# A change to a kernel

A Trainium2 kernel in raw Bass. Each change is traced through the code before it is run; then its result is given, and at the end why.

## The inputs

From the reference program:

~~~python
kernel_name = 'mk_cond_resid_d4_seqx_r8_d8b294'
~~~

The reference program's inputs, by name, type and shape:

~~~text
x: float32 [8, 128, 128]
cond_8: float32 [8, 8]
L0_cond_W_base: float32 [128, 128]
L0_cond_b_base: float32 [128]
L0_cond_As: float32 [8, 16, 128]
L0_cond_Bs: float32 [8, 128, 16]
L1_cond_weight: float32 [8, 128, 128]
L1_cond_mask: float32 [128, 128]
L1_cond_bias: float32 [128]
L2_cond_skill_gate: float32 [8, 128, 512]
L2_cond_skill_up: float32 [8, 128, 512]
L2_cond_skill_down: float32 [8, 512, 128]
L2_cond_shared_gate: float32 [128, 512]
L2_cond_shared_up: float32 [128, 512]
L2_cond_shared_down: float32 [512, 128]
L3_cond_W_up: float32 [8, 256, 128]
L3_cond_b_up: float32 [8, 256]
L3_cond_W_gate: float32 [8, 256, 128]
L3_cond_b_gate: float32 [8, 256]
L3_cond_W_down: float32 [8, 128, 256]
L3_cond_b_down: float32 [8, 128]
~~~

## The kernel

This version passes the check below.

~~~python
import concourse.bass as bass
from concourse import mybir
from contextlib import ExitStack
B, S, C = 8, 128, 128
E = 8
R = 16
I = 512
H = 256
T = I // 128
HC = H // 128
OL = E * C // 128
OH = C // OL
HALF = B // 2
N = HALF * S
TOP_K = 2
SCALING = 32.0 / R
STOP_SCALE = 1.0 / 12
NSH = 2 * T
LOWEST = -3.0e38
HEAD = 2 * C + B
_WIDTHS = [B * E, C, C, 1, 1, (2 * HC + 1) * E]
REST_PARTS = [(sum(_WIDTHS[:n]), width) for n, width in enumerate(_WIDTHS)]
REST = sum(_WIDTHS)
MIX = OL * C
WARM = 8
def build(nc, x, head, rest_in, w1, shared, skill, layer3, out):
    fp32, fp32r, i32 = mybir.dt.float32, mybir.dt.float32r, mybir.dt.int32
    ALU, ACT, AX = mybir.AluOpType, mybir.ActivationFunctionType, mybir.AxisListType
    ctx = ExitStack()
    with ctx:
        ctx.enter_context(nc.allow_non_contiguous_dma(reason="columns of biases"))
        def sb(name, shape, dt=fp32):
            return ctx.enter_context(nc.sbuf_tensor(name, shape, dt))
        def sem(name):
            return ctx.enter_context(nc.semaphore(name))
        ident = sb("ident", [128, 128])
        rev = sb("rev", [128, E])
        m1 = sb("m1", [128, B])
        m2 = sb("m2", [128, B])
        eq = sb("eq", [128, B, E])
        val = sb("val", [128, B, E])
        rank = sb("rank", [128, TOP_K, B])
        hot1 = sb("hot1", [128, B, E])
        hot2 = sb("hot2", [128, B, E])
        rest = sb("rest", [128, B, E])
        chosen = sb("chosen", [128, B * TOP_K], i32)
        shifted = sb("shifted", [128, B, E])
        expo = sb("expo", [128, B, E])
        total = sb("total", [128, B])
        rtotal = sb("rtotal", [128, B])
        prob = sb("prob", [128, B, E])
        picked = sb("picked", [128, B, E])
        pk = sb("pk", [128, B, TOP_K])
        pksum = sb("pksum", [128, B])
        rpksum = sb("rpksum", [128, B])
        wnorm = sb("wnorm", [128, B, TOP_K])
        wpart = sb("wpart", [128, B, TOP_K])
        wsel = sb("wsel", [128, B * TOP_K])
        head_sb = sb("head_sb", [128, HEAD])
        a_sb, b_sb, wcol = head_sb[:, 0:C], head_sb[:, C:2 * C], head_sb[:, 2 * C:HEAD]
        rest_sb = sb("rest_sb", [128, REST])
        condb, base_t, mask_t, b0col, b1col, bias3 = (rest_sb[:, at:at + n] for at, n in REST_PARTS)
        bias_t = bias3.rearrange("p (n e) -> p n e", e=E)
        base_i = sb("base_i", [128, C])
        warm = sb("warm", [128, 128])
        w1_sb = sb("w1_sb", [128, MIX + B * OH])
        mix1 = w1_sb[:, MIX:MIX + B * OH]
        p1 = sb("p1", [C, B, C])
        b_mix = sb("b_mix", [128, B, C])
        p0 = sb("p0", [C, B, C])
        x_t = sb("x_t", [C, B * S])
        x1_t = sb("x1_t", [C, B * S])
        x2_t = sb("x2_t", [C, B * S])
        x2s = sb("x2s", [C, B * S])
        shared_sb = sb("shared_sb", [128, 3, I])
        shared_h, shared_l = sb("shared_h", [128, 3, I], fp32r), sb("shared_l", [128, 3, I], fp32r)
        x2_h, x2_l = sb("x2_h", [C, B * S], fp32r), sb("x2_l", [C, B * S], fp32r)
        hid_h, hid_l = sb("hid_h", [128, 3, N], fp32r), sb("hid_l", [128, 3, N], fp32r)
        pair_w = sb("pair_w", [128, 2 * TOP_K, 3, I])
        gelu = sb("gelu", [128, 2, N])
        hid = sb("hid", [128, 2, N])
        w3 = sb("w3", [128, 2, 3, H])
        bias_hot = sb("bias_hot", [128, 2 * HC + 1, B, E])
        bsel = sb("bsel", [128, 2 * HC + 1, B])
        x3_t = sb("x3_t", [C, 2, S])
        half3 = sb("half3", [128, HC, S])
        tanh3 = sb("tanh3", [128, HC, S])
        gate3 = sb("gate3", [128, HC, S])
        hid3 = sb("hid3", [128, HC, S])
        out_sb = sb("out_sb", [C, 2, S])
        bank = [ctx.enter_context(nc.psum_tensor(f"bank{n}", [128, 512], fp32)) for n in range(8)]
        g_ps, u_ps = bank[0:2], bank[2:4]
        shg_ps = [bank[0], bank[1], bank[6]]
        shu_ps = [bank[2], bank[3], bank[4]]
        acc_ps = bank[4]
        sh_acc = [bank[5], bank[7]]
        up3_ps = bank[7]
        head_in, rest_landed = sem("head_in"), sem("rest_landed")
        x_loaded = [sem("x_loaded0"), sem("x_loaded1")]
        w1_in = sem("w1_in")
        shared_in = [sem(f"shared_in{n}") for n in range(3)]
        sh_high, sh_low = sem("sh_high"), sem("sh_low")
        x2_high, x2_low, hid_high, hid_low = sem("x2_high"), sem("x2_low"), sem("hid_high"), sem("hid_low")
        pair_in = [sem(f"pair_in{n}") for n in range(2 * TOP_K)]
        w3_in = [sem(f"w3_in{n}") for n in range(2)]
        stored = [sem(f"stored{n}") for n in range(2)]
        pool_step = sem("pool_step")
        consts = sem("consts")
        base_ready = sem("base_ready")
        dve_step = sem("dve_step")
        routed, shifted_ready, expo_ready = sem("routed"), sem("shifted_ready"), sem("expo_ready")
        warm_ready = sem("warm_ready")
        b_mixed, p0_done, p0_ready = [sem(f"b_mixed{n}") for n in range(2)], sem("p0_done"), sem("p0_ready")
        p1_done, p1_ready = sem("p1_done"), sem("p1_ready")
        x1_done, x1_ready = sem("x1_done"), sem("x1_ready")
        x2_done, x2_ready = sem("x2_done"), sem("x2_ready")
        g_done, u_done, gelu_ready, hid_ready, down_done = (
            sem("g_done"), sem("u_done"), sem("gelu_ready"), sem("hid_ready"), sem("down_done"))
        x2s_ready = sem("x2s_ready")
        x3_ready = sem("x3_ready")
        up3_done, gate3_done, half3_ready, tanh3_ready, gate3_ready, hid3_ready = (
            sem("up3_done"), sem("gate3_done"), sem("half3_ready"), sem("tanh3_ready"), sem("gate3_ready"), sem("hid3_ready"))
        out_done, out_ready = sem("out_done"), sem("out_ready")
        def columns(b):
            return bass.DynSlice(b * S, S)
        def at_least(v, n):
            return not isinstance(v, int) or v >= n
        def is_last(b):
            return isinstance(b, int) and b == B - 1
        def out_bank(b):
            return bank[0] if is_last(b) else bank[6]
        def gate3_bank(b):
            return bank[1] if is_last(b) else bank[5]
        def fills(b, q):
            return (b - q) // 2 + 1
        block = ctx.enter_context(nc.Block())
        @block.sync
        def _(sp):
            sp.dma_start(x_t[:, 0:N], x[:, 0:N]).then_inc(x_loaded[0], 16)
            sp.dma_start(w1_sb[:, :], w1[:, :]).then_inc(w1_in, 16)
            sp.dma_start(shared_sb[:, 0, :], shared[:, 0, :]).then_inc(shared_in[0], 16)
            sp.dma_start(x_t[:, N:2 * N], x[:, N:2 * N]).then_inc(x_loaded[1], 16)
            for n in (1, 2):
                sp.dma_start(shared_sb[:, n, :], shared[:, n, :]).then_inc(shared_in[n], 16)
            sp.wait_ge(routed, 1)
            def load_pair(b, k, q, used=None):
                slot = TOP_K * q + k
                e = sp.value_load(chosen[0:1, bass.DynSlice(TOP_K * b + k, 1)], min_val=0, max_val=E - 1)
                if used is not None:
                    sp.wait_ge(down_done, used)
                sp.dma_start(pair_w[:, slot, :, :],
                             skill[bass.DynSlice(e, 1), :, :, :].rearrange("o p n i -> (o p) n i")).then_inc(pair_in[slot], 16)
            def load_w3(b, q, used=None):
                e = sp.value_load(chosen[0:1, bass.DynSlice(TOP_K * b, 1)], min_val=0, max_val=E - 1)
                if used is not None:
                    sp.wait_ge(out_done, used)
                sp.dma_start(w3[:, q, :, :], layer3[bass.DynSlice(e, 1), :, :, :].rearrange("o p n h -> (o p) n h")
                             ).then_inc(w3_in[q], 16)
            def store(b, q):
                sp.wait_ge(out_ready, b + 1)
                sp.dma_start(out[bass.DynSlice(b, 1), :, :].rearrange("o c s -> (o c) s"),
                             out_sb[:, q, :]).then_inc(stored[q], 16)
            def refill(b, q, first=True, second=True, before_last=True):
                if first:
                    load_pair(b + 1, 1, 1 - q, NSH + TOP_K * b)
                if before_last:
                    load_w3(b, q, b - 1)
                    store(b - 2, q)
                if second:
                    load_pair(b + 2, 0, q, NSH + TOP_K * b + 1)
            for b in range(2):
                for k in range(TOP_K):
                    load_pair(b, k, b)
                load_w3(b, b)
            refill(0, 0, first=False, before_last=False)
            refill(1, 1, before_last=False)
            with sp.Fori(1, B // 2 - 1) as j:
                for q in range(2):
                    refill(2 * j + q, q)
            refill(B - 2, 0, second=False)
            refill(B - 1, 1, first=False, second=False)
            store(B - 2, 0)
            store(B - 1, 1)
            for q in range(2):
                sp.wait_ge(stored[q], 16 * (B // 2))
        @block.gpsimd
        def _(pool):
            pool.memset(ident[:, :], 0.0).then_inc(pool_step, 1)
            pool.wait_ge(pool_step, 1)
            pool.affine_select(out=ident[:, :], in_=ident[:, :], compare_op=ALU.not_equal, fill=1.0, base=0,
                               pattern=[[-1, 128]], channel_multiplier=1).then_inc(consts, 1)
            pool.iota(rev[:, :], [[-1, E]], base=E, channel_multiplier=0,
                      allow_small_or_imprecise_dtypes=True).then_inc(consts, 1)
            pool.wait_ge(head_in, 16)
            pool.tensor_tensor(b_mix[:, HALF:B, :], b_sb.unsqueeze(1).broadcast_to([128, HALF, C]),
                               wcol[:, HALF:B].unsqueeze(2).broadcast_to([128, HALF, C]),
                               ALU.mult).then_inc(b_mixed[1], 1)
            for n in range(3):
                pool.wait_ge(sh_high, n + 1)
                pool.tensor_tensor(shared_l[:, n, :], shared_sb[:, n, :], shared_h[:, n, :].bitcast(fp32),
                                   ALU.subtract).then_inc(sh_low, 1)
            for k in range(NSH):
                pool.wait_ge(hid_high, k + 1)
                pool.tensor_tensor(hid_l[:, k % 3, :], hid[:, k % 2, :], hid_h[:, k % 3, :].bitcast(fp32),
                                   ALU.subtract).then_inc(hid_low, 1)
        @block.scalar
        def _(act):
            act.dma_start(head_sb[:, :], head[:, :]).then_inc(head_in, 16)
            act.dma_start(rest_sb[:, :], rest_in[:, :]).then_inc(rest_landed, 16)
            def round_shared(n):
                act.wait_ge(shared_in[n], 16)
                act.activation(shared_h[:, n, :], shared_sb[:, n, :], ACT.Copy).then_inc(sh_high, 1)
            def stream1(h):
                act.wait_ge(x1_done, h + 1)
                act.activation(x1_t[:, N * h:N * (h + 1)], bank[h][:, :], ACT.Identity, bias=b0col).then_inc(x1_ready, 1)
            act.wait_ge(shifted_ready, 1)
            act.activation(expo[:, :, :], shifted[:, :, :], ACT.Exp).then_inc(expo_ready, 1)
            round_shared(0)
            round_shared(1)
            act.wait_ge(rest_landed, 16)
            stream1(0)
            stream1(1)
            round_shared(2)
            act.preload_act_table(ACT.Gelu_apprx_tanh)
            def gelu_step(k, n, ps):
                act.wait_ge(g_done, k + 1)
                if at_least(k, 2):
                    act.wait_ge(hid_ready, k - 1)
                act.activation(gelu[:, n, :], ps[:, :], ACT.Gelu_apprx_tanh).then_inc(gelu_ready, 1)
            def tanh_step(b, parts=1):
                n = HC // parts
                for c in range(parts):
                    act.wait_ge(half3_ready, HC * b + n * (c + 1))
                    act.activation(tanh3[:, n * c:n * (c + 1), :], half3[:, n * c:n * (c + 1), :],
                                   ACT.Tanh).then_inc(tanh3_ready, 1)
            def batch(b, last=True):
                gelu_step(NSH + TOP_K * b, 0, g_ps[0])
                gelu_step(NSH + TOP_K * b + 1, 1, g_ps[1])
                if last:
                    tanh_step(b - 1)
            def round_hidden(k):
                act.wait_ge(hid_ready, k + 1)
                if k >= 3:
                    act.wait_ge(down_done, k - 2)
                act.activation(hid_h[:, k % 3, :], hid[:, k % 2, :], ACT.Copy).then_inc(hid_high, 1)
            gelu_step(0, 0, shg_ps[0])
            for k in range(1, NSH):
                gelu_step(k, k % 2, shg_ps[k % 3])
                round_hidden(k - 1)
            round_hidden(NSH - 1)
            batch(0, last=False)
            batch(1)
            with act.Fori(1, B // 2) as j:
                for q in range(2):
                    batch(2 * j + q)
            tanh_step(B - 1, parts=HC)
        @block.vector
        def _(dve):
            steps = [0]
            def then(ins):
                steps[0] += 1
                ins.then_inc(dve_step, 1)
                dve.wait_ge(dve_step, steps[0])
            def over_e(a):
                return a.unsqueeze(2).broadcast_to([128, B, E])
            def over_b(a):
                return a.unsqueeze(1).broadcast_to([128, B, a.shape[1]])
            dve.memset(warm[:, :], 0.0).then_inc(warm_ready, 1)
            cond3 = condb.rearrange("p (b e) -> p b e", e=E)
            dve.wait_ge(head_in, 16)
            dve.tensor_tensor(b_mix[:, 0:HALF, :], b_sb.unsqueeze(1).broadcast_to([128, HALF, C]),
                              wcol[:, 0:HALF].unsqueeze(2).broadcast_to([128, HALF, C]),
                              ALU.mult).then_inc(b_mixed[0], 1)
            dve.wait_ge(consts, 2)
            dve.wait_ge(rest_landed, 16)
            dve.tensor_tensor(base_i[:, :], base_t, ident[:, :], ALU.add).then_inc(base_ready, 1)
            then(dve.reduce_max(m1[:, :], cond3, axis=AX.X))
            dve.tensor_tensor(shifted[:, :, :], cond3, over_e(m1[:, :]), ALU.subtract).then_inc(shifted_ready, 1)
            def weights0(h):
                dve.wait_ge(p0_done, h + 1)
                dve.wait_ge(base_ready, 1)
                dve.scalar_tensor_tensor(p0[:, HALF * h:HALF * (h + 1), :], bank[3 + h][:, :].rearrange("c (b o) -> c b o", o=C),
                                         SCALING, base_i[:, :].unsqueeze(1).broadcast_to([C, HALF, C]),
                                         ALU.mult, ALU.add).then_inc(p0_ready, 1)
            def weights1(h):
                dve.wait_ge(p1_done, h + 1)
                ols = slice(h * (OL // 2), (h + 1) * (OL // 2))
                dve.tensor_tensor(
                    p1[:, :, :].rearrange("t b (ol oh) -> t ol b oh", oh=OH)[:, ols, :, :],
                    bank[5 + h][:, :].rearrange("t (ol b oh) -> t ol b oh", b=B, oh=OH),
                    mask_t.rearrange("t (ol oh) -> t ol oh", oh=OH)[:, ols, :].unsqueeze(2)
                    .broadcast_to([128, OL // 2, B, OH]), ALU.mult).then_inc(p1_ready, 1)
            def route_first():
                then(dve.tensor_tensor(eq[:, :, :], cond3, over_e(m1[:, :]), ALU.is_equal))
                then(dve.tensor_tensor(val[:, :, :], eq[:, :, :], over_b(rev[:, :]), ALU.mult))
                then(dve.reduce_max(rank[:, 0, :], val[:, :, :], axis=AX.X))
            def leave_first():
                then(dve.tensor_tensor(hot1[:, :, :], val[:, :, :], over_e(rank[:, 0, :]), ALU.is_equal))
                then(dve.scalar_tensor_tensor(rest[:, :, :], hot1[:, :, :], LOWEST, cond3, ALU.mult, ALU.add))
            def route_second():
                then(dve.reduce_max(m2[:, :], rest[:, :, :], axis=AX.X))
                then(dve.tensor_tensor(eq[:, :, :], rest[:, :, :], over_e(m2[:, :]), ALU.is_equal))
                then(dve.tensor_tensor(val[:, :, :], eq[:, :, :], over_b(rev[:, :]), ALU.mult))
                then(dve.reduce_max(rank[:, 1, :], val[:, :, :], axis=AX.X))
                dve.tensor_scalar(chosen[:, :].rearrange("p (b k) -> p k b", k=TOP_K), rank[:, :, :], -1.0, float(E),
                                  ALU.mult, ALU.add).then_inc(routed, 1)
            weights0(0)
            weights0(1)
            route_first()
            weights1(0)
            weights1(1)
            leave_first()
            route_second()
            def stream2(h):
                dve.wait_ge(x2_done, h + 1)
                dve.wait_ge(x1_ready, h + 1)
                for dst, done in ((x2_h, x2_high), (x2_t, x2_ready)):
                    dve.scalar_tensor_tensor(dst[:, N * h:N * (h + 1)], bank[3 + h][:, :], b1col,
                                             x1_t[:, N * h:N * (h + 1)], ALU.add, ALU.add).then_inc(done, 1)
            def stream2_rest(h):
                dve.wait_ge(x2_ready, h + 1)
                dve.tensor_tensor(x2_l[:, N * h:N * (h + 1)], x2_t[:, N * h:N * (h + 1)],
                                  x2_h[:, N * h:N * (h + 1)].bitcast(fp32), ALU.subtract).then_inc(x2_low, 1)
            stream2(0)
            stream2_rest(0)
            stream2(1)
            def softmax():
                then(dve.tensor_tensor(hot2[:, :, :], val[:, :, :], over_e(rank[:, 1, :]), ALU.is_equal))
                dve.wait_ge(expo_ready, 1)
                then(dve.reduce_sum(total[:, :], expo[:, :, :], axis=AX.X))
                then(dve.reciprocal(rtotal[:, :], total[:, :]))
                then(dve.tensor_tensor(prob[:, :, :], expo[:, :, :], over_e(rtotal[:, :]), ALU.mult))
            def chosen_probabilities():
                for k, hot in enumerate((hot1, hot2)):
                    then(dve.tensor_tensor(picked[:, :, :], prob[:, :, :], hot[:, :, :], ALU.mult))
                    then(dve.reduce_sum(pk[:, :, k], picked[:, :, :], axis=AX.X))
            def expert_weights():
                then(dve.reduce_sum(pksum[:, :], pk[:, :, :], axis=AX.X))
                then(dve.reciprocal(rpksum[:, :], pksum[:, :]))
                then(dve.tensor_tensor(wnorm[:, :, :], pk[:, :, :],
                                       rpksum[:, :].unsqueeze(2).broadcast_to([128, B, TOP_K]), ALU.mult))
                then(dve.tensor_scalar(wpart[:, :, :], wnorm[:, :, :], 1.0 - STOP_SCALE, None, ALU.mult))
                then(dve.scalar_tensor_tensor(wsel[:, :].rearrange("p (b k) -> p b k", k=TOP_K), wnorm[:, :, :],
                                              STOP_SCALE, wpart[:, :, :], ALU.mult, ALU.add))
            def bias_columns():
                n = 2 * HC + 1
                then(dve.tensor_tensor(bias_hot[:, :, :, :], bias_t.unsqueeze(2).broadcast_to([128, n, B, E]),
                                       hot1[:, :, :].unsqueeze(1).broadcast_to([128, n, B, E]), ALU.mult))
                then(dve.reduce_sum(bsel[:, :, :], bias_hot[:, :, :, :], axis=AX.X))
            def hidden(k, n, weight=None):
                dve.wait_ge(gelu_ready, k + 1)
                dve.wait_ge(u_done, k + 1)
                if isinstance(k, int) and 2 <= k < NSH + 2:
                    dve.wait_ge(hid_low, k - 1)
                elif at_least(k, 2):
                    dve.wait_ge(down_done, k - 1)
                if weight is None:
                    dve.tensor_tensor(hid[:, n, :], gelu[:, n, :], shu_ps[k % 3][:, :], ALU.mult).then_inc(hid_ready, 1)
                else:
                    dve.scalar_tensor_tensor(hid[:, n, :], gelu[:, n, :], wsel[:, bass.DynSlice(weight, 1)],
                                             u_ps[n][:, :], ALU.mult, ALU.mult).then_inc(hid_ready, 1)
            def add_shared(h):
                dve.wait_ge(down_done, T * (h + 1))
                dve.tensor_tensor(x2s[:, N * h:N * (h + 1)], sh_acc[h][:, :], x2_t[:, N * h:N * (h + 1)],
                                  ALU.add).then_inc(x2s_ready, 1)
            def residual(b, q):
                dve.wait_ge(down_done, NSH + TOP_K * (b + 1))
                if at_least(b, 2):
                    dve.wait_ge(out_ready, b - 1)
                dve.tensor_tensor(x3_t[:, q, :], acc_ps[:, 0:S], x2s[:, columns(b)], ALU.add).then_inc(x3_ready, 1)
            def result(b, q):
                dve.wait_ge(out_done, b + 1)
                dve.wait_ge(x3_ready, b + 1)
                if at_least(b, 2):
                    dve.wait_ge(stored[q], 16 * (fills(b, q) - 1))
                dve.scalar_tensor_tensor(out_sb[:, q, :], out_bank(b)[:, 0:S], bsel[:, 2 * HC, bass.DynSlice(b, 1)],
                                         x3_t[:, q, :], ALU.add, ALU.add).then_inc(out_ready, 1)
            def halve3(b):
                dve.wait_ge(up3_done, b + 1)
                if at_least(b, 1):
                    dve.wait_ge(tanh3_ready, b)
                for c in range(HC):
                    dve.tensor_scalar(half3[:, c, :], up3_ps[:, S * c:S * (c + 1)], bsel[:, c, bass.DynSlice(b, 1)], 0.5,
                                      ALU.add, ALU.mult).then_inc(half3_ready, 1)
            def gated3(b):
                dve.wait_ge(half3_ready, HC * (b + 1))
                dve.wait_ge(gate3_done, b + 1)
                for c in range(HC):
                    dve.scalar_tensor_tensor(gate3[:, c, :], gate3_bank(b)[:, S * c:S * (c + 1)],
                                             bsel[:, HC + c, bass.DynSlice(b, 1)], half3[:, c, :],
                                             ALU.add, ALU.mult).then_inc(gate3_ready, 1)
            def silu_gate3(b, parts=1):
                dve.wait_ge(gate3_ready, HC * (b + 1))
                if at_least(b, 1):
                    dve.wait_ge(out_done, b)
                n = HC // parts
                for c in range(parts):
                    dve.wait_ge(tanh3_ready, b + 1 + c)
                    dve.scalar_tensor_tensor(hid3[:, n * c:n * (c + 1), :], tanh3[:, n * c:n * (c + 1), :], 1.0,
                                             gate3[:, n * c:n * (c + 1), :], ALU.add, ALU.mult).then_inc(hid3_ready, 1)
            def batch(b, q, last=True, before_last=True):
                hidden(NSH + TOP_K * b, 0, TOP_K * b)
                if last:
                    residual(b - 1, 1 - q)
                if before_last:
                    result(b - 2, q)
                hidden(NSH + TOP_K * b + 1, 1, TOP_K * b + 1)
                if last:
                    halve3(b - 1)
                    gated3(b - 1)
                    silu_gate3(b - 1)
            between = {0: lambda: stream2_rest(1), 1: softmax, 2: chosen_probabilities, 3: expert_weights, 4: bias_columns,
                       5: lambda: add_shared(0)}
            for k in range(NSH):
                hidden(k, k % 2)
                if k in between:
                    between[k]()
            batch(0, 0, last=False, before_last=False)
            add_shared(1)
            batch(1, 1, before_last=False)
            with dve.Fori(1, B // 2 - 1) as j:
                for q in range(2):
                    batch(2 * j + q, q)
            batch(B - 2, 0)
            hidden(NSH + TOP_K * (B - 1), 0, TOP_K * (B - 1))
            residual(B - 2, 0)
            result(B - 3, 1)
            hidden(NSH + TOP_K * (B - 1) + 1, 1, TOP_K * (B - 1) + 1)
            halve3(B - 2)
            residual(B - 1, 1)
            gated3(B - 2)
            silu_gate3(B - 2)
            halve3(B - 1)
            gated3(B - 1)
            result(B - 2, 0)
            silu_gate3(B - 1, parts=HC)
            result(B - 1, 1)
        @block.tensor
        def _(pe):
            pe.wait_ge(warm_ready, 1)
            for _ in range(WARM):
                pe.matmul(bank[6][:, 0:128], warm[:, :], warm[:, :], start=True, stop=True)
            def mix0(h):
                pe.wait_ge(head_in, 16)
                pe.wait_ge(b_mixed[h], 1)
                pe.matmul(bank[3 + h][:, :], a_sb, b_mix[:, HALF * h:HALF * (h + 1), :].rearrange("p b o -> p (b o)"),
                          start=True, stop=True).then_inc(p0_done, 1)
            def mix1_part(h):
                pe.wait_ge(w1_in, 16)
                for a in range(h * (OL // 2), (h + 1) * (OL // 2)):
                    mm = pe.matmul(bank[5 + h][:, 128 * (a % (OL // 2)):128 * (a % (OL // 2) + 1)], w1_sb[:, C * a:C * (a + 1)],
                                   mix1, start=True, stop=True)
                mm.then_inc(p1_done, 1)
            def product0(h):
                pe.wait_ge(p0_ready, h + 1)
                pe.wait_ge(x_loaded[h], 16)
                for n in range(HALF):
                    b = HALF * h + n
                    mm = pe.matmul(bank[h][:, S * n:S * (n + 1)], p0[:, b, :], x_t[:, columns(b)], start=True, stop=True)
                mm.then_inc(x1_done, 1)
            def product1(h):
                pe.wait_ge(p1_ready, 2)
                pe.wait_ge(x1_ready, h + 1)
                for n in range(HALF):
                    b = HALF * h + n
                    mm = pe.matmul(bank[3 + h][:, S * n:S * (n + 1)], p1[:, b, :], x1_t[:, columns(b)],
                                   start=True, stop=True)
                mm.then_inc(x2_done, 1)
            mix0(0)
            mix0(1)
            mix1_part(0)
            mix1_part(1)
            product0(0)
            product0(1)
            product1(0)
            product1(1)
            shared_products = ((shg_ps, g_done), (shu_ps, u_done))
            def shared_high(k, m):
                h, t, n = k // T, k % T, k % 3
                ps, _ = shared_products[m]
                if k >= 3:
                    pe.wait_ge(hid_ready, k - 2)
                if k in (1, 2):
                    pe.wait_ge(x2_ready, k)
                if t == 0:
                    pe.wait_ge(x2_high, h + 1)
                if k == 0:
                    pe.wait_ge(sh_high, m + 1)
                    pe.wait_ge(sh_low, m + 1)
                high = x2_h[:, N * h:N * (h + 1)]
                pe.matmul(ps[n][:, :], shared_h[:, m, 128 * t:128 * (t + 1)], high, start=True, stop=False)
                pe.matmul(ps[n][:, :], shared_l[:, m, 128 * t:128 * (t + 1)], high, start=False, stop=False)
            def shared_low(k, m):
                h, t, n = k // T, k % T, k % 3
                ps, done = shared_products[m]
                if t == 0:
                    pe.wait_ge(x2_low, h + 1)
                pe.matmul(ps[n][:, :], shared_h[:, m, 128 * t:128 * (t + 1)], x2_l[:, N * h:N * (h + 1)], start=False, stop=True).then_inc(done, 1)
            def shared_down(k):
                h, t, n = k // T, k % T, k % 3
                if k == 0:
                    pe.wait_ge(sh_low, 3)
                pe.wait_ge(hid_high, k + 1)
                pe.matmul(sh_acc[h][:, :], shared_h[:, 2, C * t:C * (t + 1)], hid_h[:, n, :], start=(t == 0), stop=False)
                pe.matmul(sh_acc[h][:, :], shared_l[:, 2, C * t:C * (t + 1)], hid_h[:, n, :], start=False, stop=False)
                pe.wait_ge(hid_low, k + 1)
                pe.matmul(sh_acc[h][:, :], shared_h[:, 2, C * t:C * (t + 1)], hid_l[:, n, :], start=False, stop=(t == T - 1)
                          ).then_inc(down_done, 1)
            def gate_up(b, k, q):
                slot, step = TOP_K * q + k, NSH + TOP_K * b + k
                pe.wait_ge(pair_in[slot], 16 * fills(b, q))
                pe.wait_ge(hid_ready, step - 1)
                for n, (ps, done) in enumerate(((g_ps[k], g_done), (u_ps[k], u_done))):
                    for t in range(T):
                        mm = pe.matmul(ps[:, S * t:S * (t + 1)], pair_w[:, slot, n, 128 * t:128 * (t + 1)], x2_t[:, columns(b)],
                                       start=True, stop=True)
                    mm.then_inc(done, 1)
            def down(b, k, q):
                slot, step = TOP_K * q + k, NSH + TOP_K * b + k
                pe.wait_ge(hid_ready, step + 1)
                if k == 0 and at_least(b, 1):
                    pe.wait_ge(x3_ready, b)
                for t in range(T):
                    mm = pe.matmul(acc_ps[:, 0:S], pair_w[:, slot, 2, C * t:C * (t + 1)], hid[:, k, S * t:S * (t + 1)],
                                   start=(k == 0 and t == 0), stop=(k == TOP_K - 1 and t == T - 1))
                mm.then_inc(down_done, 1)
            def product3(b, q, n):
                pe.wait_ge(w3_in[q], 16 * fills(b, q))
                pe.wait_ge(x3_ready, b + 1)
                if not at_least(b, 1):
                    pe.wait_ge(x2s_ready, 2)
                elif n == 0 or not is_last(b):
                    pe.wait_ge((half3_ready, gate3_ready)[n], HC * b)
                ps, done = ((up3_ps, up3_done), (gate3_bank(b), gate3_done))[n]
                for c in range(HC):
                    mm = pe.matmul(ps[:, S * c:S * (c + 1)], w3[:, q, n, 128 * c:128 * (c + 1)],
                                   x3_t[:, q, :], start=True, stop=True)
                mm.then_inc(done, 1)
            def up_gate3(b, q):
                product3(b, q, 0)
                product3(b, q, 1)
            def down3(b, q, parts=1):
                if at_least(b, 1) and not is_last(b):
                    pe.wait_ge(out_ready, b)
                out_ps = out_bank(b)
                for c in range(HC):
                    if c % (HC // parts) == 0:
                        pe.wait_ge(hid3_ready, b + 1 + c * parts // HC)
                    mm = pe.matmul(out_ps[:, 0:S], w3[:, q, 2, C * c:C * (c + 1)], hid3[:, c, :],
                                   start=(c == 0), stop=(c == HC - 1))
                mm.then_inc(out_done, 1)
            def batch(b, q, last=True, before_last=True):
                gate_up(b, 0, q)
                if last:
                    down(b - 1, 1, 1 - q)
                if before_last:
                    down3(b - 2, q)
                gate_up(b, 1, q)
                if last:
                    up_gate3(b - 1, 1 - q)
                down(b, 0, q)
            shared_high(0, 0)
            shared_high(0, 1)
            shared_high(1, 0)
            shared_high(1, 1)
            shared_low(0, 0)
            shared_low(0, 1)
            shared_low(1, 0)
            shared_low(1, 1)
            for k in range(2, NSH):
                for part in (shared_high, shared_low):
                    for m in range(2):
                        part(k, m)
                if k >= 3:
                    shared_down(k - 3)
            gate_up(0, 0, 0)
            shared_down(NSH - 3)
            gate_up(0, 1, 0)
            shared_down(NSH - 2)
            shared_down(NSH - 1)
            down(0, 0, 0)
            batch(1, 1, before_last=False)
            with pe.Fori(1, B // 2 - 1) as j:
                for q in range(2):
                    batch(2 * j + q, q)
            batch(B - 2, 0)
            gate_up(B - 1, 0, 1)
            down(B - 2, 1, 0)
            down3(B - 3, 1)
            gate_up(B - 1, 1, 1)
            down(B - 1, 0, 1)
            product3(B - 2, 0, 0)
            down(B - 1, 1, 1)
            product3(B - 2, 0, 1)
            up_gate3(B - 1, 1)
            down3(B - 2, 0)
            down3(B - 1, 1, parts=HC)
def kernel(**inputs):
    import numpy as _np
    import concourse.bacc as _bacc
    from concourse import mybir as _mybir
    from concourse.bass_utils import run_bass_kernel_spmd as _run
    def of(name):
        return _np.asarray(inputs[name])
    def gated(gate, up, down):
        lead = gate.shape[:-2]
        down = _np.swapaxes(down.reshape(*lead, T, 128, C), -3, -2).reshape(*lead, 128, I)
        return _np.stack([gate, up, down], axis=-2)
    up3, gate3 = (_np.swapaxes(of(name), 1, 2) for name in ("L3_cond_W_up", "L3_cond_W_gate"))
    down3 = of("L3_cond_W_down").reshape(E, C, HC, 128).transpose(0, 3, 2, 1).reshape(E, 128, H)
    bias3 = _np.concatenate([of("L3_cond_b_up").reshape(E, HC, 128), of("L3_cond_b_gate").reshape(E, HC, 128),
                             of("L3_cond_b_down").reshape(E, 1, 128)], axis=1)
    cond = of("cond_8")
    mix1 = _np.zeros((E, OH, B, OH), cond.dtype)
    for j in range(OH):
        mix1[:, j, :, j] = cond.T
    arrays = {
        "in_x": of("x").transpose(2, 0, 1).reshape(C, B * S),
        "in_head": _np.concatenate([of("L0_cond_As").reshape(128, C), _np.swapaxes(of("L0_cond_Bs"), 1, 2).reshape(128, C),
                                    _np.repeat(cond.T, R, axis=0)], axis=1),
        "in_rest": _np.concatenate([
            _np.repeat(cond.reshape(1, B * E), 128, axis=0), of("L0_cond_W_base").T, of("L1_cond_mask").T,
            of("L0_cond_b_base").reshape(C, 1), of("L1_cond_bias").reshape(C, 1),
            bias3.transpose(2, 1, 0).reshape(128, -1)], axis=1),
        "in_w1": _np.concatenate([of("L1_cond_weight").reshape(E, OL, OH, C).transpose(0, 2, 1, 3).reshape(128, MIX),
                                  mix1.reshape(128, B * OH)], axis=1),
        "in_shared": gated(of("L2_cond_shared_gate"), of("L2_cond_shared_up"), of("L2_cond_shared_down")),
        "in_skill": gated(of("L2_cond_skill_gate"), of("L2_cond_skill_up"), of("L2_cond_skill_down")),
        "in_layer3": _np.stack([up3, gate3, down3], axis=2),
    }
    nc = _bacc.Bacc("TRN2", target_bir_lowering=False, num_devices=1)
    args = []
    for name, a in arrays.items():
        arrays[name] = _np.ascontiguousarray(a)
        args.append(nc.dram_tensor(name, a.shape, _mybir.dt.from_np(a.dtype), kind="ExternalInput").ap())
    args.append(nc.dram_tensor("out_x", (B, C, S), _mybir.dt.float32, kind="ExternalOutput").ap())
    build(nc, *args)
    return _np.swapaxes(_run(nc, [arrays], core_ids=[0]).results[0]["out_x"], 1, 2)
~~~

## The check

Each version is built for the chip and then run in the instruction-level simulator with its race detector on. The run must end, and the outputs must be finite and agree with the reference within bounds. A version can fail by a data race, a semaphore race, a deadlock, NaN or inf, wrong values, a read of memory that it has not written, or a refusal by the build. The simulator fills memory that was never written with NaN and refuses most reads of bytes that still belong to an earlier tile.

## Change 1, to the kernel above

~~~diff
--- before.py
+++ after.py
@@ -83,10 +83,11 @@
         bias_hot = sb("bias_hot", [128, 2 * HC + 1, B, E])
         bsel = sb("bsel", [128, 2 * HC + 1, B])
         x3_t = sb("x3_t", [C, 2, S])
-        half3 = sb("half3", [128, HC, S])
-        tanh3 = sb("tanh3", [128, HC, S])
-        gate3 = sb("gate3", [128, HC, S])
-        hid3 = sb("hid3", [128, HC, S])
+        bhalf = sb("bhalf", [128, HC, B])
+        half3 = sb("half3", [128, 2, HC, S])
+        tanh3 = sb("tanh3", [128, 2, HC, S])
+        gate3 = sb("gate3", [128, 2, HC, S])
+        hid3 = sb("hid3", [128, 2, HC, S])
         out_sb = sb("out_sb", [C, 2, S])
         bank = [ctx.enter_context(nc.psum_tensor(f"bank{n}", [128, 512], fp32)) for n in range(8)]
         g_ps, u_ps = bank[0:2], bank[2:4]
@@ -94,7 +95,6 @@
         shu_ps = [bank[2], bank[3], bank[4]]
         acc_ps = bank[4]
         sh_acc = [bank[5], bank[7]]
-        up3_ps = bank[7]
         head_in, rest_landed = sem("head_in"), sem("rest_landed")
         x_loaded = [sem("x_loaded0"), sem("x_loaded1")]
         w1_in = sem("w1_in")
@@ -118,6 +118,7 @@
             sem("g_done"), sem("u_done"), sem("gelu_ready"), sem("hid_ready"), sem("down_done"))
         x2s_ready = sem("x2s_ready")
         x3_ready = sem("x3_ready")
+        bhalf_ready = sem("bhalf_ready")
         up3_done, gate3_done, half3_ready, tanh3_ready, gate3_ready, hid3_ready = (
             sem("up3_done"), sem("gate3_done"), sem("half3_ready"), sem("tanh3_ready"), sem("gate3_ready"), sem("hid3_ready"))
         out_done, out_ready = sem("out_done"), sem("out_ready")
@@ -129,8 +130,10 @@
             return isinstance(b, int) and b == B - 1
         def out_bank(b):
             return bank[0] if is_last(b) else bank[6]
-        def gate3_bank(b):
-            return bank[1] if is_last(b) else bank[5]
+        def up3_ps(b, c):
+            return (bank[3], bank[2])[c] if is_last(b) else bank[7]
+        def gate3_ps(b, c):
+            return (bank[1], bank[4])[c] if is_last(b) else bank[5]
         def fills(b, q):
             return (b - q) // 2 + 1
         block = ctx.enter_context(nc.Block())
@@ -227,17 +230,20 @@
                 if at_least(k, 2):
                     act.wait_ge(hid_ready, k - 1)
                 act.activation(gelu[:, n, :], ps[:, :], ACT.Gelu_apprx_tanh).then_inc(gelu_ready, 1)
-            def tanh_step(b, parts=1):
-                n = HC // parts
-                for c in range(parts):
-                    act.wait_ge(half3_ready, HC * b + n * (c + 1))
-                    act.activation(tanh3[:, n * c:n * (c + 1), :], half3[:, n * c:n * (c + 1), :],
-                                   ACT.Tanh).then_inc(tanh3_ready, 1)
-            def batch(b, last=True):
+            def half_tanh3(b, q):
+                for c in range(HC):
+                    act.wait_ge(up3_done, HC * b + (c + 1 if is_last(b) else HC))
+                    if at_least(b, 2):
+                        act.wait_ge(gate3_ready, HC * (b - 1))
+                        act.wait_ge(hid3_ready, b - 1)
+                    ps, bias = up3_ps(b, c)[:, S * c:S * (c + 1)], bhalf[:, c, bass.DynSlice(b, 1)]
+                    act.activation(half3[:, q, c, :], ps, ACT.Identity, bias=bias, scale=0.5).then_inc(half3_ready, 1)
+                    act.activation(tanh3[:, q, c, :], ps, ACT.Tanh, bias=bias, scale=0.5).then_inc(tanh3_ready, 1)
+            def batch(b, q, last=True):
                 gelu_step(NSH + TOP_K * b, 0, g_ps[0])
                 gelu_step(NSH + TOP_K * b + 1, 1, g_ps[1])
                 if last:
-                    tanh_step(b - 1)
+                    half_tanh3(b - 1, 1 - q)
             def round_hidden(k):
                 act.wait_ge(hid_ready, k + 1)
                 if k >= 3:
@@ -248,12 +254,13 @@
                 gelu_step(k, k % 2, shg_ps[k % 3])
                 round_hidden(k - 1)
             round_hidden(NSH - 1)
-            batch(0, last=False)
-            batch(1)
+            batch(0, 0, last=False)
+            act.wait_ge(bhalf_ready, 1)
+            batch(1, 1)
             with act.Fori(1, B // 2) as j:
                 for q in range(2):
-                    batch(2 * j + q)
-            tanh_step(B - 1, parts=HC)
+                    batch(2 * j + q, q)
+            half_tanh3(B - 1, 1)
         @block.vector
         def _(dve):
             steps = [0]
@@ -347,6 +354,7 @@
                 then(dve.tensor_tensor(bias_hot[:, :, :, :], bias_t.unsqueeze(2).broadcast_to([128, n, B, E]),
                                        hot1[:, :, :].unsqueeze(1).broadcast_to([128, n, B, E]), ALU.mult))
                 then(dve.reduce_sum(bsel[:, :, :], bias_hot[:, :, :, :], axis=AX.X))
+                dve.tensor_scalar(bhalf[:, :, :], bsel[:, 0:HC, :], 0.5, None, ALU.mult).then_inc(bhalf_ready, 1)
             def hidden(k, n, weight=None):
                 dve.wait_ge(gelu_ready, k + 1)
                 dve.wait_ge(u_done, k + 1)
@@ -375,29 +383,21 @@
                     dve.wait_ge(stored[q], 16 * (fills(b, q) - 1))
                 dve.scalar_tensor_tensor(out_sb[:, q, :], out_bank(b)[:, 0:S], bsel[:, 2 * HC, bass.DynSlice(b, 1)],
                                          x3_t[:, q, :], ALU.add, ALU.add).then_inc(out_ready, 1)
-            def halve3(b):
-                dve.wait_ge(up3_done, b + 1)
-                if at_least(b, 1):
-                    dve.wait_ge(tanh3_ready, b)
-                for c in range(HC):
-                    dve.tensor_scalar(half3[:, c, :], up3_ps[:, S * c:S * (c + 1)], bsel[:, c, bass.DynSlice(b, 1)], 0.5,
-                                      ALU.add, ALU.mult).then_inc(half3_ready, 1)
-            def gated3(b):
-                dve.wait_ge(half3_ready, HC * (b + 1))
-                dve.wait_ge(gate3_done, b + 1)
-                for c in range(HC):
-                    dve.scalar_tensor_tensor(gate3[:, c, :], gate3_bank(b)[:, S * c:S * (c + 1)],
-                                             bsel[:, HC + c, bass.DynSlice(b, 1)], half3[:, c, :],
-                                             ALU.add, ALU.mult).then_inc(gate3_ready, 1)
-            def silu_gate3(b, parts=1):
-                dve.wait_ge(gate3_ready, HC * (b + 1))
-                if at_least(b, 1):
-                    dve.wait_ge(out_done, b)
+            def gated3(b, q, c):
+                dve.wait_ge(half3_ready, HC * b + c + 1)
+                dve.wait_ge(gate3_done, HC * b + (c + 1 if is_last(b) else HC))
+                dve.scalar_tensor_tensor(gate3[:, q, c, :], gate3_ps(b, c)[:, S * c:S * (c + 1)],
+                                         bsel[:, HC + c, bass.DynSlice(b, 1)], half3[:, q, c, :],
+                                         ALU.add, ALU.mult).then_inc(gate3_ready, 1)
+            def silu_gate3(b, q, parts=1):
+                if at_least(b, 2):
+                    dve.wait_ge(out_done, b - 1)
                 n = HC // parts
                 for c in range(parts):
-                    dve.wait_ge(tanh3_ready, b + 1 + c)
-                    dve.scalar_tensor_tensor(hid3[:, n * c:n * (c + 1), :], tanh3[:, n * c:n * (c + 1), :], 1.0,
-                                             gate3[:, n * c:n * (c + 1), :], ALU.add, ALU.mult).then_inc(hid3_ready, 1)
+                    dve.wait_ge(gate3_ready, HC * b + n * (c + 1))
+                    dve.wait_ge(tanh3_ready, HC * b + n * (c + 1))
+                    dve.scalar_tensor_tensor(hid3[:, q, n * c:n * (c + 1), :], tanh3[:, q, n * c:n * (c + 1), :], 1.0,
+                                             gate3[:, q, n * c:n * (c + 1), :], ALU.add, ALU.mult).then_inc(hid3_ready, 1)
             def batch(b, q, last=True, before_last=True):
                 hidden(NSH + TOP_K * b, 0, TOP_K * b)
                 if last:
@@ -406,9 +406,9 @@
                     result(b - 2, q)
                 hidden(NSH + TOP_K * b + 1, 1, TOP_K * b + 1)
                 if last:
-                    halve3(b - 1)
-                    gated3(b - 1)
-                    silu_gate3(b - 1)
+                    for c in range(HC):
+                        gated3(b - 1, 1 - q, c)
+                    silu_gate3(b - 1, 1 - q)
             between = {0: lambda: stream2_rest(1), 1: softmax, 2: chosen_probabilities, 3: expert_weights, 4: bias_columns,
                        5: lambda: add_shared(0)}
             for k in range(NSH):
@@ -426,14 +426,14 @@
             residual(B - 2, 0)
             result(B - 3, 1)
             hidden(NSH + TOP_K * (B - 1) + 1, 1, TOP_K * (B - 1) + 1)
-            halve3(B - 2)
             residual(B - 1, 1)
-            gated3(B - 2)
-            silu_gate3(B - 2)
-            halve3(B - 1)
-            gated3(B - 1)
+            for c in range(HC):
+                gated3(B - 2, 0, c)
+            silu_gate3(B - 2, 0)
+            for c in range(HC):
+                gated3(B - 1, 1, c)
+            silu_gate3(B - 1, 1, parts=HC)
             result(B - 2, 0)
-            silu_gate3(B - 1, parts=HC)
             result(B - 1, 1)
         @block.tensor
         def _(pe):
@@ -524,21 +524,19 @@
                     mm = pe.matmul(acc_ps[:, 0:S], pair_w[:, slot, 2, C * t:C * (t + 1)], hid[:, k, S * t:S * (t + 1)],
                                    start=(k == 0 and t == 0), stop=(k == TOP_K - 1 and t == T - 1))
                 mm.then_inc(down_done, 1)
-            def product3(b, q, n):
+            def product3(b, q, n, c):
                 pe.wait_ge(w3_in[q], 16 * fills(b, q))
                 pe.wait_ge(x3_ready, b + 1)
                 if not at_least(b, 1):
                     pe.wait_ge(x2s_ready, 2)
-                elif n == 0 or not is_last(b):
-                    pe.wait_ge((half3_ready, gate3_ready)[n], HC * b)
-                ps, done = ((up3_ps, up3_done), (gate3_bank(b), gate3_done))[n]
+                elif not is_last(b):
+                    pe.wait_ge((tanh3_ready, gate3_ready)[n], HC * b)
+                ps, done = ((up3_ps(b, c), up3_done), (gate3_ps(b, c), gate3_done))[n]
+                pe.matmul(ps[:, S * c:S * (c + 1)], w3[:, q, n, 128 * c:128 * (c + 1)],
+                          x3_t[:, q, :], start=True, stop=True).then_inc(done, 1)
+            def both_chunks3(b, q, n):
                 for c in range(HC):
-                    mm = pe.matmul(ps[:, S * c:S * (c + 1)], w3[:, q, n, 128 * c:128 * (c + 1)],
-                                   x3_t[:, q, :], start=True, stop=True)
-                mm.then_inc(done, 1)
-            def up_gate3(b, q):
-                product3(b, q, 0)
-                product3(b, q, 1)
+                    product3(b, q, n, c)
             def down3(b, q, parts=1):
                 if at_least(b, 1) and not is_last(b):
                     pe.wait_ge(out_ready, b)
@@ -546,7 +544,7 @@
                 for c in range(HC):
                     if c % (HC // parts) == 0:
                         pe.wait_ge(hid3_ready, b + 1 + c * parts // HC)
-                    mm = pe.matmul(out_ps[:, 0:S], w3[:, q, 2, C * c:C * (c + 1)], hid3[:, c, :],
+                    mm = pe.matmul(out_ps[:, 0:S], w3[:, q, 2, C * c:C * (c + 1)], hid3[:, q, c, :],
                                    start=(c == 0), stop=(c == HC - 1))
                 mm.then_inc(out_done, 1)
             def batch(b, q, last=True, before_last=True):
@@ -557,7 +555,8 @@
                     down3(b - 2, q)
                 gate_up(b, 1, q)
                 if last:
-                    up_gate3(b - 1, 1 - q)
+                    both_chunks3(b - 1, 1 - q, 0)
+                    both_chunks3(b - 1, 1 - q, 1)
                 down(b, 0, q)
             shared_high(0, 0)
             shared_high(0, 1)
@@ -589,10 +588,11 @@
             down3(B - 3, 1)
             gate_up(B - 1, 1, 1)
             down(B - 1, 0, 1)
-            product3(B - 2, 0, 0)
+            both_chunks3(B - 2, 0, 0)
             down(B - 1, 1, 1)
-            product3(B - 2, 0, 1)
-            up_gate3(B - 1, 1)
+            both_chunks3(B - 2, 0, 1)
+            both_chunks3(B - 1, 1, 0)
+            both_chunks3(B - 1, 1, 1)
             down3(B - 2, 0)
             down3(B - 1, 1, parts=HC)
 def kernel(**inputs):
~~~

### Trace

1. The diff in order.
 - `bhalf` [128,2,8] is new. `half3`, `tanh3`, `gate3` and `hid3` gain a slot dimension of 2.
 - `up3_ps` becomes a function: bank 7, or banks 3 and 2 for the last batch. `gate3_ps` gives bank 5, or banks 1 and 4 for the last.
 - Semaphore `bhalf_ready` is new.
 - Scalar: `tanh_step` becomes `half_tanh3`, reading PSUM twice per chunk. `half3_ready` moves to this engine, and `tanh3_ready` now counts 2 per batch.
 - Vector: `halve3` is removed, `gated3` is per chunk, `silu_gate3` is slotted, and the tail is reordered.
 - Tensor: `product3` is per chunk, so `up3_done` and `gate3_done` count 2 per batch. `down3` reads `hid3[:, q, c, :]`.

2. Space and names. The four tensors grow by 1 KiB per partition each, and `bhalf` adds 64 bytes. The largest tensors are `pair_w` (24 KiB), three shared tensors of 6 KiB, and x-like tensors of 4 KiB. The whole is about 127 KiB, far below the usable 208 KiB. The old `up3_ps` value was used only in `halve3` and `product3`, both rewritten.

3. `bhalf`. It is written by `dve.tensor_scalar(bhalf..., bsel[:, 0:HC, :], 0.5, None, ALU.mult)` after `then(dve.reduce_sum(bsel...))`, whose wait covers the same-engine read after write. It runs after `hidden(4, 0)`. Scalar executes `act.wait_ge(bhalf_ready, 1)` before `batch(1, 1)`, the first user. The bias is a [128,1] SBUF column and the scale an immediate. The Trainium skill states that ACTIVATE computes `func(scale * in + bias)`, so the results are 0.5·(up + b) and its tanh, equal to the old `(up + b) * 0.5`. The offset is an index expression of the same kind that the vector code uses for `bsel`.

4. Counts, first trips. In batch 1, tensor runs `both_chunks3(0, 0, 0)` and `both_chunks3(0, 0, 1)`, waiting `x2s_ready` 2, which frees banks 5 and 7 from the shared sums. `up3_done` becomes 2. Scalar waits `HC * 0 + HC` = 2, and no slot wait applies at b = 0. `half3_ready` and `tanh3_ready` reach 2. Vector waits `half3_ready` 1 then 2, `gate3_done` 2; `gate3_ready` reaches 2; silu waits 2 and 2 and raises `hid3_ready` to 1. These agree.

5. Loop trips. For j = 1, q = 0, b is 2, and the call is `half_tanh3(1, 1)`. `at_least` is true for an expression, so it waits `gate3_ready` 0 and `hid3_ready` 0, which are already met. `up3_done` is awaited at 4. For j = 2, q = 1, b is 5: `half_tanh3(4, 0)` waits `gate3_ready` 6 and `hid3_ready` 3, that is batches 0 to 2, the last users of slot 0, and `up3_done` 10. Slot parity: b - 1 = 2j + q - 1 has parity 1 - q, as passed.

6. Could a slot be overwritten too soon? `half3` is read by `gated3(b-2)`, covered by `gate3_ready` at 2(b-1). `tanh3` is read by `silu_gate3(b-2)`, covered by `hid3_ready` at b-1. `hid3` is read by `down3(b-2)`; `silu_gate3(b)` waits `out_done` b-1, which includes it. `gate3` has both writer and reader on the strict-FIFO vector engine, and the write after read is in program order.

7. Could tensor rewrite bank 7 while scalar still reads it? `product3(b, q, 0, c)` waits `tanh3_ready` at 2b. Both tanh reads of batch b-1 are then complete. Each half read precedes its tanh in scalar's strict FIFO queue; the final count includes both chunks. Scalar reads only after both chunk products, so no bank-7 write meets a read. Bank 5: `gate3_ready` at 2b guards the rewrite, and vector's `gate3_done` wait for 2b+2 guards the read. For c = 0 of a batch the same wait is used, so chunk 1 is not being written meanwhile.

8. Last batch, b = 7, has no bank-release wait in `product3` except `x3_ready` 8. Is each new bank free?
 - Banks 3 and 2 (`u_ps`) were read last by `hidden` steps of batch 7. `down(7, 1)` waits `hid_ready` for both, and `residual(7)` waits its `down_done`.
 - Bank 1 (`g_ps[1]`) was read by gelu, whose `gelu_ready` is awaited by that `hidden`.
 - Bank 4 (`acc_ps`) was read by `residual(7)` itself, which raises `x3_ready` to 8.
 - Bank 0, for the output, was free since the gelu of step 22.
 
 Chunk 0 and chunk 1 use different banks, so scalar may read bank 3 while tensor fills bank 2, and vector may read bank 1 while bank 4 is filled. The fine waits `HC * b + c + 1` = 15, 16 match these splits.

9. Does the tail order make a cycle? Tensor: up(6), `down(7, 1)`, gate(6), up(7), gate(7), `down3(6)`, `down3(7)`.
 - up(6) needs `x3_ready` 7 and `tanh3_ready` 12, both from earlier work.
 - `down(7, 1)` needs the final hidden, which vector issued before `residual(7)`.
 - gate(6) needs `gate3_ready` 12, from batch 5.
 - Scalar's `half_tanh3(6, 0)` needs `up3_done` 14, then `half_tanh3(7, 1)` needs `gate3_ready` 12, `hid3_ready` 6 and `up3_done` 15, 16.
 - Vector's `gated3(6)` follows. `silu_gate3(6)` waits `out_done` 5. `gated3(7)` waits `gate3_done` 15 and 16, reached without `result(6)` or `result(7)`. `silu_gate3(7)` waits `out_done` 6, given by `down3(5)` earlier.
 - `down3(6)` waits `hid3_ready` 7 and `out_ready` 6; `result(5)` was issued earlier. `result(6)` and `result(7)` then have their outputs.
 
 The moved `result(B - 2, 0)` blocks nothing that precedes it. No cycle.

10. `down3(7)` with parts 2 waits `hid3_ready` 8 and 9. Batches 0 to 6 give 7 and the last silu gives two more. Its `gate3_ready` waits are 15 and 16, and its `tanh3_ready` waits 15 and 16. All match.

11. Mid-loop cycle? Tensor batch b runs up(b-1) after `gate_up(b, 1)`. Scalar has issued both gelus of b before waiting for it, and vector has issued both `hidden` steps of b before `gated3(b-1)`. Gate(b-1) waits only on batch b-2 results. `x3_t[q]` is still protected by `residual`'s `out_ready` wait, and `w3` by `out_done`. Nothing circular.

12. Semaphores. `half3_ready` is now raised only by scalar, every other changed counter by one engine. No wait can be met by a different engine's increment.

13. Weighing. No fault was found. The riskiest access is the last batch's gate chunk in bank 4, the accumulator of the skill products; `pe.wait_ge(x3_ready, b + 1)` with b = 7 closes it, because `residual(7)` is its last reader. A smaller uncertainty is the register-offset bias on the scalar engine. The forecast is a pass.

Verdict before the run: it passes the check (chance of passing: 90 in 100).

### Result

The version passed the check. It also gave the right result on a Trainium2 chip.

## Why change 1 passed

A near version failed with a data race:

~~~text
RaceCondition: Single-core race (core 0)
WRITE(gate3) without proper synchronization with prior op READ(gate3) which is DVE instruction #102, but this WRITE is only synchronized with DVE instructions through #101.
Prior Instruction I-987 : DVE TensorScalarPtr wait:S[tanh3_ready]>=14 out=[dt.float32@hid3_set:[[256, 128], [1, 256]]] in=[dt.float32@tanh3_set:[[512, 128], [1, 256]], 1, dt.float32@gate3_set:[[256, 128], [1, 256]]] op0=AluOpType.add reverse0=False op1=AluOpType.mult reverse1=False apply_transpose=False is_tensor_scalar_addr=False is_scalar_tensor_tensor=True is_tensor_tensor_scan=False negate_second_output=False  update:S[hid3_ready]++1
[cut]
~~~

From that version to this one (the hunks that bear on the fault; one other is left out):

~~~diff
--- before.py
+++ after.py
@@ -87,6 +87,6 @@
         half3 = sb("half3", [128, 2, HC, S])
         tanh3 = sb("tanh3", [128, 2, HC, S])
-        gate3 = sb("gate3", [128, HC, S])
-        hid3 = sb("hid3", [128, HC, S])
+        gate3 = sb("gate3", [128, 2, HC, S])
+        hid3 = sb("hid3", [128, 2, HC, S])
         out_sb = sb("out_sb", [C, 2, S])
         bank = [ctx.enter_context(nc.psum_tensor(f"bank{n}", [128, 512], fp32)) for n in range(8)]
@@ -387,16 +387,16 @@
                 dve.wait_ge(half3_ready, HC * b + c + 1)
                 dve.wait_ge(gate3_done, HC * b + (c + 1 if is_last(b) else HC))
-                dve.scalar_tensor_tensor(gate3[:, c, :], gate3_ps(b, c)[:, S * c:S * (c + 1)],
+                dve.scalar_tensor_tensor(gate3[:, q, c, :], gate3_ps(b, c)[:, S * c:S * (c + 1)],
                                          bsel[:, HC + c, bass.DynSlice(b, 1)], half3[:, q, c, :],
                                          ALU.add, ALU.mult).then_inc(gate3_ready, 1)
             def silu_gate3(b, q, parts=1):
-                if at_least(b, 1):
-                    dve.wait_ge(out_done, b)
+                if at_least(b, 2):
+                    dve.wait_ge(out_done, b - 1)
                 n = HC // parts
                 for c in range(parts):
                     dve.wait_ge(gate3_ready, HC * b + n * (c + 1))
                     dve.wait_ge(tanh3_ready, HC * b + n * (c + 1))
-                    dve.scalar_tensor_tensor(hid3[:, n * c:n * (c + 1), :], tanh3[:, q, n * c:n * (c + 1), :], 1.0,
-                                             gate3[:, n * c:n * (c + 1), :], ALU.add, ALU.mult).then_inc(hid3_ready, 1)
+                    dve.scalar_tensor_tensor(hid3[:, q, n * c:n * (c + 1), :], tanh3[:, q, n * c:n * (c + 1), :], 1.0,
+                                             gate3[:, q, n * c:n * (c + 1), :], ALU.add, ALU.mult).then_inc(hid3_ready, 1)
             def batch(b, q, last=True, before_last=True):
                 hidden(NSH + TOP_K * b, 0, TOP_K * b)
~~~

Weakest place: the back-to-back vector steps in the tail, where `gated3(B - 1, 1, c)` directly follows `silu_gate3(B - 2, 0)`.

In the near version `gate3` had one slot. The message names the read with `S[tanh3_ready]>=14`, which is 2·6+2, so `silu_gate3` of batch 6; the unsynchronized write is a `gated3` of batch 7, since nothing else writes `gate3` after that read. Its half and gate waits did not show that read finished, since `hid3_ready` at b - 1 = 6 covers only batches 0 to 5. The rule, from the message: being on the same vector queue does not order a write after an earlier read; a wait or an explicit drain must.

Now batch 7 writes slot 1, last read by batch 5. Scalar's `act.wait_ge(hid3_ready, b - 1)` asks for 6, so batch 5's silu has completed before scalar raises `half3_ready`, and `gated3` waits on that at 15 and 16.

In the original kernel, likely, `dve.wait_ge(half3_ready, HC * (b + 1))` protected the single slot: `halve3(B - 1)` ran on vector after batch 6's silu.

The two `hid3` slots match the relaxed `dve.wait_ge(out_done, b - 1)`, which covers `down3` of batch b-2.

The trace in hindsight. Steps 8 to 10 traced the tail's waits correctly, but the deciding access was closed for a wrong reason. Step 6 is wrong to close `gate3` by "both writer and reader on the strict-FIFO vector engine, and the write after read is in program order": the near version had exactly that order and was reported as a race. The true closure is `hid3_ready` 6 through scalar to `half3_ready`; step 6 itself counted the first link, `hid3_ready` at b-1, for `tanh3`. Step 13 then ranked bank 4 as riskiest and missed `gate3`. Step 2's list of the largest tensors leaves out `hid_h`, `hid_l` and `w3`, also 6 KiB each, though its total stands. Step 11's "waits only on batch b-2 results" leaves out `x3_ready`, which up(b-1) has already awaited. The result settles the register-offset bias doubt, for both the simulator and the chip run.

To carry over. When double-buffering or moving steps on the vector engine, follow a semaphore chain from the last reader's completion to the next write of the same slot, even when both are on that engine.
